# A change to a kernel

A Trainium2 kernel in Tile for eight cores. Each change is traced through the code before it is run; then its result is given, and at the end why.

## The inputs

From the reference program:

~~~python
kernel_name = 'mk_prb_d1_jaxref_r4_5e4d83'
~~~

The reference program's inputs, by name, type and shape, before any split over the cores:

~~~text
L0_attn_x: bfloat16 [2, 1024, 512]
L0_attn_Wq: bfloat16 [512, 512]
L0_attn_Wk: bfloat16 [512, 512]
L0_attn_Wv: bfloat16 [512, 512]
L0_attn_Wg: bfloat16 [512, 512]
L0_attn_Wo: bfloat16 [512, 512]
L0_attn_gamma: bfloat16 [512]
L0_attn_beta: bfloat16 [512]
L0_ffn_up_kernel: bfloat16 [512, 2048]
L0_ffn_up_bias: bfloat16 [2048]
L0_ffn_down_kernel: bfloat16 [2048, 512]
L0_ffn_down_bias: bfloat16 [512]
~~~

## The kernel

This version passes the check below. Parts that the changes do not touch are left out, as marked.

~~~python
from contextlib import ExitStack
import concourse.bass as bass
import concourse.tile as tile
from concourse import mybir
from concourse.libnrt import PhysicalAddress, get_dma_mask_from_physical, logical_to_physical_core_id
BF = mybir.dt.bfloat16
F32 = mybir.dt.float32
I16 = mybir.dt.int16
A = mybir.AluOpType
ACT = mybir.ActivationFunctionType
X = mybir.AxisListType.X
D = 512
EPS = 1e-5
_CORES8 = ("core_a", "core_b", "hbm")
def input_shard_spec():
    head = (("core_b", "hbm"), None)
    return {
        "L0_attn_Wq": head,
        "L0_attn_Wk": head,
        "L0_attn_Wv": head,
        "L0_attn_Wg": head,
        "L0_ffn_up_kernel": (None, _CORES8),
        "L0_ffn_down_kernel": (_CORES8, None),
        "L0_ffn_down_bias": (_CORES8,),
        "L0_attn_Wo": (_CORES8, None),
    }
def kernel(tc: tile.TileContext, ins: dict, outs: list) -> None:
# ... lines 28 to 30 left out
    V, S, P, T = nc.vector, nc.scalar, nc.gpsimd, nc.tensor
# ... lines 32 to 35 left out
    ):
        def mk(shape, dt, name):
            return sb.tile(shape, dt, name=name)
        wup = mk([128, 2, 8, 512], BF, "wup")
        wdn = mk([128, 2, 8, 512], BF, "wdn")
# ... lines 41 to 47 left out
        ) as cc:
# ... lines 49 to 55 left out
            def load_w(nm):
                nc.scalar.dma_start(out=wn[nm][:], in_=ins["L0_attn_W" + nm][:, :])
            xb = mk([128, 8, 512], BF, "xb")
            def load_x(n0, n1):
                nc.sync.dma_start(
                    out=xb[:, n0:n1, :],
                    in_=x[bass.ds(bidx, 1), 128 * n0:128 * n1, :].rearrange("o (n p) d -> p (o n) d", p=128),
                )
# ... lines 64 to 89 left out
            L = mk([128, 4, 32], BF, "Lmat")
# ... lines 91 to 103 left out
            P.affine_select(out=Lc[:], in_=Lc[:], compare_op=A.is_ge, fill=0.0, base=0,
                            pattern=[[-32, 4], [0, 32]], channel_multiplier=1)
            P.tensor_tensor(out=L[:], in0=L[:], in1=Lc[:], op=A.add)
            H = mk([128, 8], BF, "Hmat")
            P.memset(H[:], 1.0)
# ... lines 109 to 133 left out
            M = [mk([128, 32, 17], F32, f"M{i}") for i in range(2)]
            Ts = [mk([128, 32, 17], BF, f"T{i}") for i in range(2)]
            for i in range(2):
                V.memset(dfull[i][:, :, 16:17], 0.0)
                V.memset(M[i][:, :, 16:17], 0.0)
            def quant(pq, wt, G, tag, E):
                am = mk([128, G, 4], F32, tag + "am")
                g = G // len(pq)
                for k, part in enumerate(pq):
                    V.tensor_reduce(out=am[:, g * k:g * k + g], in_=part, axis=X, op=A.max, apply_absolute_value=True)
                    yield
                ab = mk([128, G, 4], BF, tag + "ab")
                V.tensor_scalar(out=ab[:], in0=am[:], scalar1=1e-30, scalar2=None, op0=A.max)
                yield
                sc4 = mk([128, G, 4], BF, tag + "sc4")
                V.tensor_scalar(out=sc4[:].bitcast(I16), in0=ab[:].bitcast(I16), scalar1=0x7F80, scalar2=None,
                                op0=A.bitwise_and)
                yield
                inv = mk([128, G, 4], BF, tag + "inv")
                V.tensor_scalar(out=inv[:].bitcast(I16), in0=sc4[:].bitcast(I16), scalar1=-1, scalar2=0x7F00 + 0x100,
                                op0=A.mult, op1=A.add)
                yield
                def over_rows(t):
                    return t[:].unsqueeze(2).to_broadcast([128, G, 32, 4])
                xs = mk([128, G, 32, 4], BF, tag + "xs")
                E["xs"].tensor_tensor(out=xs[:], in0=wt, in1=over_rows(inv), op=A.mult)
                yield
                pe = mk([128, G, 32, 4], BF, tag + "pe")
                V.tensor_scalar(out=pe[:].bitcast(I16), in0=xs[:].bitcast(I16), scalar1=0x7F80, scalar2=None,
                                op0=A.bitwise_and)
                yield
                V.tensor_scalar(out=xs[:].bitcast(I16), in0=xs[:].bitcast(I16), scalar1=1, scalar2=None,
                                op0=A.bitwise_or)
                yield
                V.tensor_scalar(out=pe[:], in0=pe[:], scalar1=1.0, scalar2=96.0, op0=A.max, op1=A.mult)
                yield
                E["as"].tensor_tensor(out=xs[:], in0=xs[:], in1=pe[:], op=A.add)
                yield
                E["as"].tensor_tensor(out=xs[:], in0=xs[:], in1=pe[:], op=A.subtract)
                yield
                V.tensor_scalar(out=xs[:], in0=xs[:], scalar1=6.0, scalar2=-6.0, op0=A.min, op1=A.max)
                yield
                sc = mk([128, G, 4], BF, tag + "sc")
                V.tensor_scalar(out=sc[:], in0=sc4[:], scalar1=0.25, scalar2=None, op0=A.mult)
                yield
                qf = mk([128, G, 128], BF, tag + "qf")
                E["qf"].tensor_tensor(out=qf[:].rearrange("p g (j b) -> p g j b", j=32), in0=xs[:],
                                in1=over_rows(sc), op=A.mult)
                yield qf
            def steps(g, n):
                for _ in range(n):
                    r = next(g)
                return r
            def evac(eng, out, in_):
                return S.copy(out=out, in_=in_) if eng is S else eng.tensor_copy(out, in_)
            wT = mk([128, 4, 4, 128], BF, "wT")
            wT_at = {"q": 0, "k": 1, "v": 2, "g": 3}
# ... lines 191 to 209 left out
            def w_mean(nm):
                sm = mk([128, 1], F32, "wsum" + nm)
                S.activation(out=junk[:], in_=wn[nm][:], func=ACT.Copy, accum_out=sm[:])
                mean[nm] = mk([128, 1], F32, "wnm" + nm)
                S.activation(out=mean[nm][:], in_=sm[:], func=ACT.Copy, scale=-1.0 / D)
            def shift(E, out, in_, col):
                if E is V:
                    V.tensor_scalar(out=out, in0=in_, scalar1=col, scalar2=None, op0=A.add)
                elif E is S:
                    S.activation(out=out, in_=in_, func=ACT.Identity, bias=col)
                else:
                    P.tensor_tensor(out=out, in0=in_, in1=col.to_broadcast([128, 512]), op=A.add)
            def w_centre(nm, E):
                shift(E, wc[nm][:], wn[nm][:], mean[nm][:])
            def w_transpose(nm):
                p_w = pw.tile([128, 4, 128], BF, name="p_w", tag="w")
                for kt in range(4):
                    T.transpose(p_w[:, kt, :], wc[nm][:, 128 * kt:128 * kt + 128], ident[:])
                psum["w" + nm] = p_w
            def w_evac(nm):
                S.activation(out=wT[:, :, wT_at[nm], :], in_=psum["w" + nm][:], func=ACT.Copy,
                             scale=-1.0 if nm == "g" else 1.0)
            def x_transpose(n0):
                p_x = pt.tile([128, 4, 2, 128], BF, name="p_x", tag="tr")
                for i in range(2):
                    for kt in range(4):
                        T.transpose(p_x[:, kt, i, :], xb[:, n0 + i, 128 * kt:128 * kt + 128], ident[:])
                psum["x", n0] = p_x
            def x_evac(n0, eng):
                evac(eng, xT[:, :, 128 * n0:128 * n0 + 256].rearrange("p k (i t) -> p k i t", i=2), psum["x", n0][:])
            def gram(n0):
                p_gm = pw.tile([128, 2, 129], F32, name="p_gm", tag="w")
                for i in range(2):
                    for kt in range(4):
                        xs = xT[:, kt, 128 * (n0 + i):128 * (n0 + i) + 128]
                        T.matmul(p_gm[:, i, 0:128], lhsT=xs, rhs=xs, start=kt == 0, stop=kt == 3)
                    for kt in range(4):
                        xs = xT[:, kt, 128 * (n0 + i):128 * (n0 + i) + 128]
                        T.matmul(p_gm[:, i, 128:129], lhsT=xs, rhs=onesm[:, 0:1], start=kt == 0, stop=kt == 3)
                psum["gm", n0] = p_gm
            def sums(n0):
                p_gm = pw.tile([128, 2, 129], F32, name="p_gm", tag="w")
                for i in range(2):
                    for kt in range(4):
                        xs = xT[:, kt, 128 * (n0 + i):128 * (n0 + i) + 128]
                        T.matmul(p_gm[:, i, 128:129], lhsT=xs, rhs=onesm[:, 0:1], start=kt == 0, stop=kt == 3)
                psum["gm", n0] = p_gm
            def sums_read(n0):
                V.tensor_copy(sx[:, n0:n0 + 2], psum["gm", n0][:, :, 128])
            def x_square(n0):
                for n in (n0, n0 + 1):
                    S.activation(out=junk[:], in_=xb[:, n, :], func=ACT.Square, scale=D ** -0.5, accum_out=ss[:, n:n + 1])
            def gram_read(n0):
                for i in range(2):
                    n = n0 + i
                    dj = mk([128, 128], F32, f"dj{n}")
                    V.scalar_tensor_tensor(out=dj[:], in0=psum["gm", n0][:, i, 0:128], scalar=1.0 / D, in1=ident[:],
                                           op0=A.mult, op1=A.mult, accum_out=ss[:, n:n + 1])
                V.tensor_copy(sx[:, n0:n0 + 2], psum["gm", n0][:, :, 128])
            def halves(hf):
                return slice(512 * hf, 512 * hf + 512), slice(4 * hf, 4 * hf + 4)
            lv = [mk([128, 4], F32, f"lv{hf}") for hf in range(2)]
            def rstd_a(hf):
                n4 = slice(4 * hf, 4 * hf + 4)
                V.scalar_tensor_tensor(out=m2[:, n4], in0=sx[:, n4], scalar=1.0 / (D * D), in1=sx[:, n4], op0=A.mult, op1=A.mult)
                V.scalar_tensor_tensor(out=ss[:, n4], in0=ss[:, n4], scalar=EPS, in1=m2[:, n4], op0=A.add, op1=A.subtract)
            def rstd_b(hf):
                n4 = slice(4 * hf, 4 * hf + 4)
                S.activation(out=lv[hf][:], in_=ss[:, n4], func=ACT.Ln)
                S.activation(out=rs[:, n4], in_=lv[hf][:], func=ACT.Exp, scale=-0.5)
            def rstd_c(hf):
                n4 = slice(4 * hf, 4 * hf + 4)
                V.scalar_tensor_tensor(out=rs2[:, n4], in0=rs[:, n4], scalar=32.0 ** -0.5, in1=rs[:, n4], op0=A.mult, op1=A.mult)
            def vg(n0):
                p_vg = pm.tile([128, 2, 256], F32, name="p_vg", tag="mm")
                for i in range(2):
                    n = n0 + i
                    for kt in range(4):
                        T.matmul(p_vg[:, i, :], lhsT=xT[:, kt, 128 * n:128 * n + 128],
                                 rhs=wT[:, kt, 2:4, :].rearrange("p a b -> p (a b)"), start=kt == 0, stop=kt == 3)
                psum["vg", n0] = p_vg
            def ez_read(n0):
                for n in (n0, n0 + 1):
                    S.activation(out=ez[:, n, :], in_=psum["vg", n0][:, n - n0, 128:256], func=ACT.Exp, scale=rs[:, n:n + 1])
            def vt_read(n0, E=V):
                for n in (n0, n0 + 1):
                    if E is S:
                        S.activation(out=vt[:, n, :], in_=psum["vg", n0][:, n - n0, 0:128], func=ACT.Copy, scale=rs2[:, n:n + 1])
                        continue
                    V.tensor_scalar(out=vt[:, n, :], in0=psum["vg", n0][:, n - n0, 0:128], scalar1=rs2[:, n:n + 1],
                                    scalar2=None, op0=A.mult)
            def gate_clamp(hf):
                _, n4 = halves(hf)
                V.tensor_scalar(out=ez[:, n4, :], in0=ez[:, n4, :], scalar1=1e18, scalar2=None, op0=A.min)
            def gate(hf):
                _, n4 = halves(hf)
                S.activation(out=gt[:, n4, :], in_=ez[:, n4, :], func=ACT.Ln, bias=1.0)
            def decay(hf):
                p_b = pq.tile([128, 512], F32, name="p_b", tag="q")
                for i in range(4):
                    T.matmul(p_b[:, 128 * i:128 * i + 128], lhsT=gt[:, 4 * hf + i, :],
                             rhs=L[:].rearrange("p a b -> p (a b)"), start=True, stop=True)
                p_h = pt.tile([128, 4, 8], F32, name="p_h", tag="tr")
                for i in range(4):
                    T.matmul(p_h[:, i, :], lhsT=gt[:, 4 * hf + i, :], rhs=H[:], start=True, stop=True)
                psum["b", hf] = p_b
                psum["h", hf] = p_h
            def en_read(hf):
                S.activation(out=en[:, halves(hf)[0]], in_=psum["b", hf][:], func=ACT.Exp, scale=1.0)
            def ep_read(hf):
                S.activation(out=ep[:, halves(hf)[0]], in_=psum["b", hf][:], func=ACT.Exp, scale=-1.0)
            def half_sums(hf):
                V.tensor_copy(hs[:, 32 * hf:32 * hf + 32], psum["h", hf][:].rearrange("p a b -> p (a b)"))
            ds = [mk([128, 16], F32, f"ds{hf}") for hf in range(2)]
            dd = [mk([128, 16], F32, f"dd{hf}") for hf in range(2)]
            def decay_sum(hf):
                hv = hs[:, 32 * hf:32 * hf + 32].rearrange("p (c t) -> p c t", t=2)
                if hf == 0:
                    V.tensor_tensor(out=ds[hf][:, 0:15], in0=hv[:, 0:15, 1], in1=hv[:, 1:16, 0], op=A.add)
                    V.tensor_copy(ds[hf][:, 15:16], hv[:, 15, 1:2])
                else:
                    V.tensor_tensor(out=ds[hf][:, 1:16], in0=hv[:, 0:15, 1], in1=hv[:, 1:16, 0], op=A.add)
                    V.tensor_copy(ds[hf][:, 0:1], hv[:, 0, 0:1])
            def decay_exp(hf):
                S.activation(out=dd[hf][:], in_=ds[hf][:], func=ACT.Exp, scale=-1.0)
            def decay_full(hf):
                P.tensor_copy(dfull[hf][:, :, 0:16], dd[hf][:].unsqueeze(1).to_broadcast([128, 32, 16]))
            def qk(nm, hf):
                sl, _ = halves(hf)
                pool, tag = {("k", 0): (pw, "w"), ("q", 0): (pw, "w"), ("k", 1): (pm, "mm"), ("q", 1): (pm, "mm")}[nm, hf]
                p_qk = pool.tile([128, 512], F32, name="p_qk", tag=tag)
                for kt in range(4):
                    T.matmul(p_qk[:], lhsT=wT[:, kt, wT_at[nm], :], rhs=xT[:, kt, sl], start=kt == 0, stop=kt == 3)
                psum[nm, hf] = p_qk
            def qk_read(nm, hf):
                sl, _ = halves(hf)
                dst, e = (k1, en) if nm == "k" else (q1, ep)
                V.scalar_tensor_tensor(out=dst[:, sl], in0=e[:, sl], scalar=1e30, in1=psum[nm, hf][:],
                                       op0=A.min, op1=A.mult)
            def k_transpose(hf):
                p_kt = pt.tile([128, 4, 128], BF, name="p_kt", tag="tr")
                for i in range(4):
                    n = 4 * hf + i
                    T.transpose(p_kt[:, i, :], k1[:, 128 * n:128 * n + 128], ident[:])
                psum["kt", hf] = p_kt
            def k_evac(hf, E=S):
                evac(E, kt_[:, halves(hf)[1], :], psum["kt", hf][:])
            mvo = mk([128, 2, 2], F32, "mvo")
# ... lines 358 to 361 left out
            def own_sum(i):
                t, k = i // 2, i % 2
                S.activation(out=junk[:], in_=xo[:, t, :], func=(ACT.Copy, ACT.Square)[k], scale=(1.0 / D, D ** -0.5)[k],
                             accum_out=mvo[:, k, t:t + 1])
            def own_bn(t):
                st = mk([128, 6], F32, f"bst{t}")
                mv = mk([128, 2], F32, f"bmv{t}")
                V.bn_stats(out=st[:], in_=xo[:, t, :])
                V.bn_aggr(out=mv[:], in_=st[:])
                V.tensor_copy(mvo[:, 0, t:t + 1], mv[:, 0:1])
                V.scalar_tensor_tensor(out=mvo[:, 1, t:t + 1], in0=mv[:, 0:1], scalar=mv[:, 0:1], in1=mv[:, 1:2],
                                       op0=A.mult, op1=A.add)
            def own_stats():
                P.tensor_tensor(out=veo[:], in0=mvo[:, 0, :], in1=mvo[:, 0, :], op=A.mult)
                P.tensor_tensor(out=veo[:], in0=mvo[:, 1, :], in1=veo[:], op=A.subtract)
                P.tensor_scalar(out=veo[:], in0=veo[:], scalar1=EPS, scalar2=None, op0=A.add)
                P.tensor_tensor(out=rso[:], in0=veo[:], in1=nhalf[:], op=A.pow)
                P.tensor_tensor(out=nmr[:], in0=mvo[:, 0, :], in1=rso[:], op=A.mult)
                P.tensor_scalar(out=nmr[:], in0=nmr[:], scalar1=-1.0, scalar2=None, op0=A.mult)
            xn = [mk([128, 4, 32, 4], BF, f"xn{t}") for t in range(2)]
            def own_norm(t, E=V):
                src = xo[:, t, :].rearrange("p (k b j) -> p k j b", j=32, b=4)
                m, r = mvo[:, 0, t:t + 1], rso[:, t:t + 1]
                if E is V:
                    V.tensor_scalar(out=xn[t][:], in0=src, scalar1=m, scalar2=r, op0=A.subtract, op1=A.mult)
                elif E is S:
                    S.activation(out=xn[t][:], in_=src, func=ACT.Identity, scale=r, bias=nmr[:, t:t + 1])
                else:
                    dev = mk([128, 512], F32, f"dev{t}")
                    P.tensor_tensor(out=dev[:], in0=xo[:, t, :], in1=m.to_broadcast([128, 512]), op=A.subtract)
                    P.tensor_tensor(out=xn[t][:], in0=dev[:].rearrange("p (k b j) -> p k j b", j=32, b=4),
                                    in1=r.unsqueeze(2).unsqueeze(3).to_broadcast([128, 4, 32, 4]), op=A.mult)
            def own_transpose(t):
                p_x = pt.tile([128, 4, 128], BF, name="p_xn", tag="tr")
                for i in range(4):
                    T.transpose(p_x[:, i, :], xn[t][:, i].rearrange("p a b -> p (a b)"), ident[:])
                psum["xn", t] = p_x
            def own_evac(t, eng):
                evac(eng, xnT[:, :, 128 * t:128 * t + 128], psum["xn", t][:])
            ub = mk([128, 16], F32, "ub")
            ubp = mk([8, 2, 32, 4], BF, "ubp")
            def ub_pack(E=P):
                E.tensor_copy(ubp[:], ubr[:].rearrange("p (h b j) -> p h j b", j=32, b=4))
            def vectors():
                p_g = pt.tile([128, 24], BF, name="p_g", tag="tr")
                for fh in range(2):
                    T.transpose(p_g[:, 8 * fh:8 * fh + 8], ubp[:, fh].rearrange("p a b -> p (a b)"), ident[0:8, 0:8])
                T.transpose(p_g[:, 16:24], gbr[:], ident[0:8, 0:8])
                psum["vec"] = p_g
            def vectors_read():
                p_g = psum["vec"]
                V.tensor_copy(ub[:], p_g[:, 0:16])
                V.tensor_copy(gf[:], p_g[:, 16:20])
                V.tensor_copy(gb[:, :, 0:2].rearrange("p c t -> p t c"), p_g[:, 16:24].rearrange("p (t c) -> p t c", t=2))
# ... lines 416 to 418 left out
            def wo_transpose():
                p_w = pt.tile([128, 4, 64], BF, name="p_wo", tag="tr")
                for ct in range(4):
                    T.transpose(p_w[:, ct, :], wo_n[:, 128 * ct:128 * ct + 128], ident[0:64, 0:64])
                psum["wo"] = p_w
            def wo_evac(eng):
                evac(eng, woT[:], psum["wo"][:])
            def wo_gamma(E):
                E.tensor_tensor(out=wop[:, 0:4, :], in0=woT[:], in1=gf[:].unsqueeze(2).to_broadcast([128, 4, 64]), op=A.mult)
            def const_rows():
                psum["cb"] = pt.tile([128, 64], F32, name="p_cb", tag="tr")
                for ct in range(4):
                    T.matmul(psum["cb"][:], lhsT=gb[:, ct, :], rhs=woT[:, ct, :], start=ct == 0, stop=False)
                T.matmul(psum["cb"][:], lhsT=sel[:], rhs=dbr[:], start=False, stop=True)
            def const_rows_read(E):
                evac(E, wop[:, 4, :], psum["cb"][:])
            def wo_send():
                inc = cc.remote_dma_broadcast_einops(woR[:], wop[:].rearrange("p a b -> p (a b)"),
                                                     remote_sem=cc.sems[5], repeat="R p c -> S p R c")
                cc.wait_inc(cc.sems[5], inc, acquire=[woR[:]])
            hT = mk([128, 16, 256], BF, "hT")
            def up(fh, g):
                p_u = pm.tile([128, 2, 256], F32, name="p_u", tag="mm")
                for k in range(2):
                    for i in range(4):
                        T.matmul(p_u[:, k, :], lhsT=wup[:, fh, 2 * g + k, 128 * i:128 * i + 128], rhs=xnT[:, i, :],
                                 start=i == 0, stop=i == 3)
                psum["u", fh, g] = p_u
            def gelu(fh, g):
                for k in range(2):
                    r = 2 * g + k
                    S.activation(out=hT[:, 2 * r + fh, :], in_=psum["u", fh, g][:, k, :], func=ACT.Gelu_apprx_tanh,
                                 bias=ub[:, 8 * fh + r:8 * fh + r + 1])
            dnq = [mk([128, 512], BF, f"dnq{ch}") for ch in range(2)]
            d_qf = [None, None]
            wt_dn = mk([128, 8, 32, 4], BF, "wt_dn")
            dn_src, qd = [], []
            def dn_transpose():
                p_dn = pq.tile([128, 8, 128], BF, name="p_dn", tag="q")
                dn_src.append(p_dn[:].rearrange("p g (b j) -> p g b j", j=32))
                for dq in range(4):
                    for fh in range(2):
                        T.transpose(p_dn[:, 2 * dq + fh, :], dn_n[:, fh, 128 * dq:128 * dq + 128], ident[:])
                for ch in range(2):
                    qd.append(quant([dn_src[0][:, 4 * ch:4 * ch + 4]], wt_dn[:, 4 * ch:4 * ch + 4], 4, f"d{ch}", ({"xs": P, "as": V, "qf": P}, {"xs": P, "as": V, "qf": P})[ch]))
            def dn_copy():
                for ch in range(2):
                    S.copy(out=wt_dn[:, 4 * ch:4 * ch + 4].rearrange("p g j b -> p g b j"),
                           in_=dn_src[0][:, 4 * ch:4 * ch + 4])
            def dn_back(ch):
                pb = pt.tile([128, 2, 256], BF, name="pb_dn", tag="tr")
                for fh in range(2):
                    for dq in range(2):
                        T.transpose(pb[:, fh, 128 * dq:128 * dq + 128], d_qf[ch][:, 2 * dq + fh, :], ident[:])
                psum["pd", ch] = pb
            def dn_pack(ch, E=S):
                evac(E, dnq[ch][:], psum["pd", ch][:].rearrange("p a b -> p (a b)"))
            def dn_send(ch):
                inc = cc.remote_dma_broadcast_einops(wdn[:, ch], dnq[ch][:], remote_sem=cc.sems[1 + ch],
                                                     repeat="R p c -> S p R c")
                cc.wait_inc(cc.sems[1 + ch], inc, acquire=[wdn[:, ch]])
            res = mk([128, 2, 512], BF, "res")
            wt_up = mk([128, 8, 32, 4], BF, "wt_up")
            up_src = []
            qu, u_qf = [None, None], [None, None]
            def up_transpose(nh):
                p_up = pq.tile([128, 4, 128], BF, name="p_up", tag="q")
                for kt in range(4):
                    T.transpose(p_up[:, kt, :], up_n[:, kt, 128 * nh:128 * nh + 128], ident[:])
                up_src.append(p_up[:].rearrange("p g (b j) -> p g b j", j=32))
                qu[nh] = quant([up_src[-1]], wt_up[:, 4 * nh:4 * nh + 4], 4, f"u{nh}", ({"xs": V, "as": V, "qf": P}, {"xs": V, "as": P, "qf": P})[nh])
                src[nh] = up_src[-1]
            src = [None, None]
            def up_copy(nh):
                S.copy(out=wt_up[:, 4 * nh:4 * nh + 4].rearrange("p g j b -> p g b j"), in_=src[nh])
            upq = mk([128, 2, 4, 32, 4], BF, "upq")
            pb_up = [None, None]
            def up_back(nh):
                pb_up[nh] = pt.tile([128, 4, 128], BF, name="pb_up", tag="tr")
                for kt in range(4):
                    T.transpose(pb_up[nh][:, kt, :], u_qf[nh][:, kt, :], ident[:])
            def up_pack(nh, eng):
                evac(eng, upq[:, nh].rearrange("p k j b -> p k b j"), pb_up[nh][:].rearrange("p k (b j) -> p k b j", j=32))
            def up_send(nh):
                inc_u = cc.remote_dma_broadcast_einops(
                    wup[:, nh], upq[:, nh].rearrange("p i j b -> p (i j b)"), remote_sem=cc.sems[3 + nh],
                    repeat="R p c -> S p R c")
                cc.wait_inc(cc.sems[3 + nh], inc_u, acquire=[wup[:, nh]])
            def chunks(hf):
                for c in range(16 * hf, 16 * hf + 16):
                    for h in range(4):
                        yield c, c // 4, c % 4, slice(32 * (c % 4), 32 * (c % 4) + 32), slice(32 * h, 32 * h + 32), h
            def after(ins, done):
                tc.add_manual_dep(ins.ins, done.ins.name, mybir.DependencyInfo(
                    mybir.DependencyClass.Sync, mybir.DependencyReason.DATA),
                    reason="row tiles of one bank in turn")
            def scores(hf, done=()):
                done = list(done)
                for c, n, s, sp, hp, h in chunks(hf):
                    cs = slice(32 * c, 32 * c + 32)
                    m = T.matmul(GL[sp, h, 0, n, :], lhsT=k1[hp, cs], rhs=q1[hp, cs], start=True, stop=True)
                    if n == 4 * hf:
                        for d in done:
                            after(m, d)
            def states(hf):
                for c, n, s, sp, hp, h in chunks(hf):
                    T.matmul(GL[hp, s, 1, n, :], lhsT=kt_[sp, n, hp], rhs=vt[sp, n, hp], start=True, stop=True)
            def states_read(hf, E=S):
                if hf == 0:
                    evac(E, M[0][:, :, 0:16].rearrange("p v (n s) -> p s n v", s=4), GL[:, :, 1, 0:4])
                else:
                    o = M[1][:, :, 1:17].rearrange("p v (n s) -> p s n v", s=4)
                    evac(E, o[:, 0:3], GL[:, 0:3, 1, 4:8])
                    evac(E, o[:, 3, 0:3], GL[:, 3, 1, 4:7])
            def scan(hf):
                if hf:
                    V.tensor_copy(M[1][:, :, 0], Ts[0][:, :, 15])
                V.tensor_tensor_scan(out=Ts[hf][:].rearrange("p a b -> p (a b)"),
                                     data0=M[hf][:].rearrange("p a b -> p (a b)"),
                                     data1=dfull[hf][:].rearrange("p a b -> p (a b)"), initial=0.0,
                                     op0=A.add, op1=A.mult)
            def mask(hf):
                n4 = slice(4 * hf, 4 * hf + 4)
                V.copy_predicated(Asb[:, :, n4], cmask[:, 0:4].unsqueeze(1).to_broadcast([128, 4, 4, 32]),
                                  GL[:, :, 0, n4])
            def intra(hf):
                for c, n, s, sp, hp, h in chunks(hf):
                    T.matmul(GL[hp, s, 0, n, :], lhsT=vt[sp, n, hp], rhs=Asb[sp, h, n, :],
                             start=n == 0, stop=False)
            def marker():
                p_k = pt.tile([128, 1], F32, name="p_k", tag="tr")
                tc.keep_in_program_order(
                    T.matmul(p_k[:], lhsT=onesm[:], rhs=onesm[:, 0:1], start=True, stop=True))
                psum["mark"] = p_k
            def marker_read():
                mark = mk([1, 1], F32, "mark")
                return S.copy(out=mark[:], in_=psum["mark"][0:1, :])
            def inter(hf, marked):
                for c, n, s, sp, hp, h in chunks(hf):
                    if c == 0:
                        continue
                    st = Ts[0][hp, :, c - 1] if hf == 0 else Ts[1][hp, :, c - 16]
                    m = T.matmul(GL[hp, s, 0, n, :], lhsT=st, rhs=q1[hp, 32 * c:32 * c + 32], start=False,
                                 stop=n == 7)
                    if c <= 4:
                        after(m, marked)
            y = [mk([128, 8, 2, 32], BF, f"y{i}") for i in range(2)]
            def y_read(i, E):
                evac(E, y[i][:].rearrange("p n s t -> p s n t"), GL[:, 2 * i:2 * i + 2, 0, :])
            def y_send():
                inc_y = 0
                for i in range(2):
                    inc_y += cc.remote_dma_broadcast_einops(
                        yr[:, :, 64 * i:64 * i + 64], y[i][:].rearrange("p n s t -> p (n s t)"),
                        remote_sem=cc.sems[0], rearrange="R p (S t) -> S p R t")
                cc.wait_inc(cc.sems[0], inc_y, acquire=[yr[:]])
            def gelu_table():
                S.preload_act_table_set("gelu_apprx_tanh_and_others")
# ... lines 577 to 579 left out
            ry = mk([128, 2], F32, "ry")
            att = mk([128, 2, 512], F32, "att")
            def y_square(E=V):
                if E is S:
                    S.activation(out=ysq[:], in_=yr[:], func=ACT.Square)
                else:
                    E.tensor_tensor(out=ysq[:], in0=yr[:], in1=yr[:], op=A.mult)
            def y_sums():
                p_s = pt.tile([128, 2, 2], F32, name="p_s", tag="tr")
                for t in range(2):
                    for k, src in enumerate((yr, ysq)):
                        for j in range(4):
                            T.matmul(p_s[:, k, t:t + 1], lhsT=src[:, 4 * t + j, :], rhs=onesm[:, 0:1], start=j == 0, stop=j == 3)
                psum["ps"] = p_s
            e2 = mk([128, 2], F32, "e2")
            def y_eps():
                P.tensor_scalar(out=e2[:], in0=veo[:], scalar1=EPS, scalar2=None, op0=A.mult)
            def y_var():
                p_s = psum["ps"]
                V.tensor_copy(ms[:], p_s[:])
                V.scalar_tensor_tensor(out=var[:], in0=ms[:, 0, :], scalar=-1.0 / (D * D), in1=ms[:, 0, :], op0=A.mult, op1=A.mult)
                V.scalar_tensor_tensor(out=var[:], in0=ms[:, 1, :], scalar=1.0 / D, in1=var[:], op0=A.mult, op1=A.add)
                V.tensor_tensor(out=var[:], in0=var[:], in1=e2[:], op=A.add)
            def y_rstd():
                P.tensor_tensor(out=ry[:], in0=var[:], in1=nhalf[:], op=A.pow)
            yrow = mk([128, 2, 128], BF, "yrow")
            def y_cols():
                P.tensor_scalar(out=ycol[:, :, 0], in0=ms[:, 0, :], scalar1=-1.0 / D, scalar2=None, op0=A.mult)
                P.tensor_tensor(out=ycol[:, :, 1], in0=var[:], in1=ry[:], op=A.mult)
            def y_rows():
                p_r = pt.tile([128, 2, 128], BF, name="p_r", tag="tr")
                for t in range(2):
                    T.transpose(p_r[:, t, :], ycol[:, t, :], ident[:])
                psum["rt"] = p_r
            def y_rows_read():
                V.tensor_copy(yrow[:], psum["rt"][:])
            def attn(t):
                psum["o", t] = po.tile([128, 512], F32, name=f"p_o{t}")
                for j in range(4):
                    T.matmul(psum["o", t][:], lhsT=yr[:, 4 * t + j, :], rhs=woR[:, :, 64 * j:64 * j + 64], start=j == 0, stop=False)
            def attn_fin(t):
                T.matmul(psum["o", t][:], lhsT=yrow[:, t, :], rhs=woR[:, :, 256:320], start=False, stop=True)
            def attn_read(t):
                V.scalar_tensor_tensor(out=att[:, t, :], in0=psum["o", t][:], scalar=ry[:, t:t + 1], in1=xo[:, t, :],
                                       op0=A.mult, op1=A.add)
            def part(ch, z):
                c0 = 256 * ch + (128 if z == "b" else 0)
                return c0 % 256, slice(c0, c0 + (128 if z else 256))
            def down(ch, t, z=""):
                if ("d", ch, t) not in psum:
                    psum["d", ch, t] = (pm.tile([128, 256], F32, name="p_d", tag="mm") if (ch, t) in ((0, 1), (1, 1))
                                        else po.tile([128, 256], F32, name=f"p_d{ch}{t}"))
                o, cs = part(ch, z)
                ps = slice(o, o + cs.stop - cs.start)
                for r in range(8):
                    for fh in range(2):
                        w0 = 256 * fh + o
                        T.matmul(psum["d", ch, t][:, ps], lhsT=hT[:, 2 * r + fh, 128 * t:128 * t + 128],
                                 rhs=wdn[:, ch, r, w0:w0 + cs.stop - cs.start], start=r == 0 and fh == 0,
                                 stop=r == 7 and fh == 1)
            def result(ch, t, z=""):
                o, cs = part(ch, z)
                V.tensor_tensor(out=res[:, t, cs], in0=psum["d", ch, t][:, o:o + cs.stop - cs.start], in1=att[:, t, cs], op=A.add)
            with (
                tc.manual_schedule(engines={mybir.EngineType.PE, mybir.EngineType.DVE, mybir.EngineType.Activation, mybir.EngineType.Pool}),
                ExitStack() as stack,
            ):
                def psum_pools(*names):
                    return [stack.enter_context(tc.psum_pool(name=nm, bufs=n)) for nm, n in names]
                pw, pq = psum_pools(("pw", 2), ("pq", 2))
                p_dummy = pm.tile([128, 512], F32, name="p_dummy", tag="mm")
                for _ in range(7):
                    T.matmul(p_dummy[:], lhsT=warm[:, 0:128], rhs=warm[:], start=True, stop=True)
                w_mean("g")
                w_mean("v")
                w_centre("g", V)
                w_transpose("g")
                w_mean("k")
                x_transpose(0)
                x_square(0)
                w_centre("k", V)
# ... lines 661 to 676 left out
                up_transpose(1)
                rstd_a(0)
                w_transpose("q")
                up_copy(1)
                vg(2)
                x_evac(6, V)
                rstd_b(0)
                steps(qu[1], 1)
                w_evac("q")
                gram(6)
                rstd_c(0)
                own_sum(0)
                steps(qu[1], 3)
                wo_transpose()
                vt_read(2)
                own_sum(3)
                vg(0)
                gram_read(6)
                wo_evac(S)
                ez_read(2)
                steps(qu[1], 1)
                gram(4)
                ez_read(0)
                steps(qu[1], 3)
                vg(4)
                vt_read(0, S)
                gate_clamp(0)
                steps(qu[1], 2)
                own_sum(2)
                gram_read(4)
                up_transpose(0)
                gate(0)
                rstd_a(1)
                vg(6)
                steps(qu[0], 1)
                rstd_b(1)
                ez_read(4)
                rstd_c(1)
                ub_pack(V)
                decay(0)
                steps(qu[0], 3)
                up_copy(0)
                vectors()
                w_transpose("k")
                steps(qu[1], 2)
                qk("q", 0)
                ez_read(6)
                vectors_read()
                u_qf[1] = steps(qu[1], 1)
                half_sums(0)
                w_evac("k")
                gate_clamp(1)
                ep_read(0)
                steps(qu[0], 1)
                qk("k", 0)
                decay_sum(0)
                wo_gamma(P)
                gate(1)
                steps(qu[0], 3)
                vt_read(4, S)
                const_rows()
                qk_read("q", 0)
                up_back(1)
                decay_exp(0)
                en_read(0)
                qk("q", 1)
                decay_full(0)
                const_rows_read(V)
                steps(qu[0], 2)
                up_pack(1, S)
                own_sum(1)
                decay(1)
                up_send(1)
                qk_read("k", 0)
                wo_send()
                dn_transpose()
                en_read(1)
                own_stats()
                steps(qu[0], 2)
                k_transpose(0)
                half_sums(1)
                dn_copy()
                decay_sum(1)
                vt_read(6)
                k_evac(0)
                steps(qd[1], 1)
                qk("k", 1)
                decay_exp(1)
                y_eps()
                own_norm(1, S)
                own_norm(0)
                u_qf[0] = steps(qu[0], 1)
                steps(qd[0], 1)
                own_transpose(0)
                ep_read(1)
                own_transpose(1)
                own_evac(0, V)
                decay_full(1)
                stack.close()
                (pg,) = psum_pools(("pg", 1))
                GL = pg.tile([128, 4, 2, 8, 32], F32, name="GL")
                scores(0)
                own_evac(1, S)
                qk_read("q", 1)
                states(0)
                gelu_table()
                up_back(0)
                steps(qd[0], 3)
                up(1, 2)
                qk_read("k", 1)
                steps(qd[0], 1)
                states_read(0, V)
                up_pack(0, S)
                k_transpose(1)
                up(1, 1)
                gelu(1, 2)
                up_send(0)
                mask(0)
                k_evac(1)
                steps(qd[1], 3)
                scores(1)
                gelu(1, 1)
                steps(qd[0], 3)
                states(1)
                steps(qd[1], 1)
                up(1, 3)
                steps(qd[0], 2)
                states_read(1)
                steps(qd[1], 3)
                up(1, 0)
                gelu(1, 3)
                steps(qd[0], 2)
                mask(1)
                d_qf[0] = steps(qd[0], 1)
                up(0, 0)
                gelu(1, 0)
                steps(qd[1], 2)
                intra(0)
                intra(1)
                gelu(0, 0)
                steps(qd[1], 2)
                marker()
                scan(0)
                dn_back(0)
                d_qf[1] = steps(qd[1], 1)
                marked = marker_read()
                up(0, 1)
                dn_pack(0)
                dn_send(0)
                scan(1)
                up(0, 2)
                gelu(0, 1)
                inter(0, marked)
                gelu(0, 2)
                inter(1, marked)
                dn_back(1)
                y_read(0, S)
                up(0, 3)
                y_read(1, S)
                dn_pack(1)
                y_send()
                stack.close()
                (po,) = psum_pools(("po", 1))
                gelu(0, 3)
                dn_send(1)
                down(0, 1)
                y_square()
                y_sums()
                attn(0)
                y_var()
                y_rstd()
                down(1, 1)
                y_cols()
                y_rows()
                attn(1)
                y_rows_read()
                attn_fin(1)
                attn_fin(0)
                attn_read(1)
                down(1, 0)
                result(1, 1)
                result(0, 1)
                attn_read(0)
                down(0, 0)
                result(1, 0)
                result(0, 0)
            for arm in tc.SwitchCoreId([mybir.EngineType.Pool, mybir.EngineType.SP], n=128):
                first = arm.logical - arm.logical % 8
                r = arm.logical % 8
                dst = PhysicalAddress.from_phys(logical_to_physical_core_id(first))
                for k, (c0, w, t, p0, p1) in enumerate(((256, 256, 1, 0, 128), (0, 256, 1, 0, 128), (256, 256, 0, 0, 128), (0, 256, 0, 0, 64), (0, 256, 0, 64, 128))):
                    cs, ps = slice(c0, c0 + w), slice(p0, p1)
                    if r:
                        cc.remote_dma(gath[ps, r, t, cs], res[ps, t, cs], remote_sem=cc.sems[6 + k],
                                      pid=dst.pnc, routing_id=dst.rid,
                                      dma_engine_mask=get_dma_mask_from_physical(int(arm), dst.phys))
                    else:
                        inc = sum(get_dma_mask_from_physical(logical_to_physical_core_id(first + o), dst.phys).bit_count()
                                  for o in range(1, 8))
                        nc.sync.dma_start(out=out[t, p0:p1, cs], in_=res[ps, t, cs])
                        cc.wait_inc(cc.sems[6 + k], inc, acquire=[gath[ps, 1:8, t, cs]])
                        nc.sync.dma_start(out=out[t, 128:1024, cs].rearrange("(r p) d -> p r d", p=128)[ps],
                                          in_=gath[ps, 1:8, t, cs])
~~~

## The check

Each version is built for the chip and then run in the instruction-level simulator with its race detector on. The run must end, and the outputs must be finite and agree with the reference within bounds. A version can fail by a data race, a semaphore race, a deadlock, NaN or inf, wrong values, a read of memory that it has not written, or a refusal by the build. The simulator fills memory that was never written with NaN and refuses most reads of bytes that still belong to an earlier tile. Tile gives a tile its slot at its first write; tiles of one tag take their slots in the order in which the code first writes them, while other ready work may be reordered; a deadlock over slots is found when the kernel is built.

## Change 1, to the kernel above

~~~diff
--- before.py
+++ after.py
@@ -614,7 +614,7 @@
             def y_rows_read():
                 V.tensor_copy(yrow[:], psum["rt"][:])
             def attn(t):
-                psum["o", t] = po.tile([128, 512], F32, name=f"p_o{t}")
+                psum["o", t] = (pm.tile([128, 512], F32, name="p_o", tag="mm") if t in () else po.tile([128, 512], F32, name=f"p_o{t}"))
                 for j in range(4):
                     T.matmul(psum["o", t][:], lhsT=yr[:, 4 * t + j, :], rhs=woR[:, :, 64 * j:64 * j + 64], start=j == 0, stop=False)
             def attn_fin(t):
@@ -622,24 +622,18 @@
             def attn_read(t):
                 V.scalar_tensor_tensor(out=att[:, t, :], in0=psum["o", t][:], scalar=ry[:, t:t + 1], in1=xo[:, t, :],
                                        op0=A.mult, op1=A.add)
-            def part(ch, z):
-                c0 = 256 * ch + (128 if z == "b" else 0)
-                return c0 % 256, slice(c0, c0 + (128 if z else 256))
-            def down(ch, t, z=""):
-                if ("d", ch, t) not in psum:
-                    psum["d", ch, t] = (pm.tile([128, 256], F32, name="p_d", tag="mm") if (ch, t) in ((0, 1), (1, 1))
+            def down(ch, t, fh):
+                opens = ("d", ch, t) not in psum
+                if opens:
+                    psum["d", ch, t] = (pm.tile([128, 256], F32, name="p_d", tag="mm") if (ch, t) in ((0, 0), (1, 0))
                                         else po.tile([128, 256], F32, name=f"p_d{ch}{t}"))
-                o, cs = part(ch, z)
-                ps = slice(o, o + cs.stop - cs.start)
                 for r in range(8):
-                    for fh in range(2):
-                        w0 = 256 * fh + o
-                        T.matmul(psum["d", ch, t][:, ps], lhsT=hT[:, 2 * r + fh, 128 * t:128 * t + 128],
-                                 rhs=wdn[:, ch, r, w0:w0 + cs.stop - cs.start], start=r == 0 and fh == 0,
-                                 stop=r == 7 and fh == 1)
-            def result(ch, t, z=""):
-                o, cs = part(ch, z)
-                V.tensor_tensor(out=res[:, t, cs], in0=psum["d", ch, t][:, o:o + cs.stop - cs.start], in1=att[:, t, cs], op=A.add)
+                    T.matmul(psum["d", ch, t][:], lhsT=hT[:, 2 * r + fh, 128 * t:128 * t + 128],
+                             rhs=wdn[:, ch, r, 256 * fh:256 * fh + 256], start=opens and r == 0, stop=not opens and r == 7)
+            def result(ch, t):
+                cs = slice(256 * ch, 256 * ch + 256)
+                V.tensor_tensor(out=res[:, t, cs], in0=psum["d", ch, t][:], in1=att[:, t, cs], op=A.add)
+                nc.scalar.dma_start(out=out[t, 0:128, cs], in_=res[:, t, cs])
             with (
                 tc.manual_schedule(engines={mybir.EngineType.PE, mybir.EngineType.DVE, mybir.EngineType.Activation, mybir.EngineType.Pool}),
                 ExitStack() as stack,
@@ -744,11 +738,11 @@
                 const_rows_read(V)
                 steps(qu[0], 2)
                 up_pack(1, S)
+                wo_send()
                 own_sum(1)
                 decay(1)
                 up_send(1)
                 qk_read("k", 0)
-                wo_send()
                 dn_transpose()
                 en_read(1)
                 own_stats()
@@ -761,15 +755,15 @@
                 k_evac(0)
                 steps(qd[1], 1)
                 qk("k", 1)
+                u_qf[0] = steps(qu[0], 1)
                 decay_exp(1)
-                y_eps()
                 own_norm(1, S)
                 own_norm(0)
-                u_qf[0] = steps(qu[0], 1)
                 steps(qd[0], 1)
                 own_transpose(0)
                 ep_read(1)
                 own_transpose(1)
+                y_eps()
                 own_evac(0, V)
                 decay_full(1)
                 stack.close()
@@ -782,34 +776,34 @@
                 gelu_table()
                 up_back(0)
                 steps(qd[0], 3)
-                up(1, 2)
                 qk_read("k", 1)
                 steps(qd[0], 1)
+                up(1, 2)
                 states_read(0, V)
                 up_pack(0, S)
                 k_transpose(1)
-                up(1, 1)
-                gelu(1, 2)
                 up_send(0)
                 mask(0)
+                gelu(1, 2)
+                up(1, 1)
+                steps(qd[1], 3)
                 k_evac(1)
-                steps(qd[1], 3)
+                steps(qd[0], 3)
                 scores(1)
+                steps(qd[1], 1)
                 gelu(1, 1)
-                steps(qd[0], 3)
                 states(1)
-                steps(qd[1], 1)
-                up(1, 3)
+                up(1, 0)
                 steps(qd[0], 2)
                 states_read(1)
                 steps(qd[1], 3)
-                up(1, 0)
-                gelu(1, 3)
+                up(1, 3)
+                gelu(1, 0)
                 steps(qd[0], 2)
                 mask(1)
                 d_qf[0] = steps(qd[0], 1)
                 up(0, 0)
-                gelu(1, 0)
+                gelu(1, 3)
                 steps(qd[1], 2)
                 intra(0)
                 intra(1)
@@ -820,51 +814,55 @@
                 dn_back(0)
                 d_qf[1] = steps(qd[1], 1)
                 marked = marker_read()
-                up(0, 1)
+                up(0, 2)
                 dn_pack(0)
                 dn_send(0)
                 scan(1)
-                up(0, 2)
-                gelu(0, 1)
                 inter(0, marked)
                 gelu(0, 2)
                 inter(1, marked)
-                dn_back(1)
+                up(0, 1)
                 y_read(0, S)
-                up(0, 3)
                 y_read(1, S)
-                dn_pack(1)
                 y_send()
                 stack.close()
                 (po,) = psum_pools(("po", 1))
+                down(0, 1, 1)
+                gelu(0, 1)
+                down(0, 0, 1)
+                y_square()
+                attn(0)
+                y_sums()
+                dn_back(1)
+                y_var()
+                up(0, 3)
+                dn_pack(1)
+                y_rstd()
+                attn(1)
                 gelu(0, 3)
                 dn_send(1)
-                down(0, 1)
-                y_square()
-                y_sums()
-                attn(0)
-                y_var()
-                y_rstd()
-                down(1, 1)
                 y_cols()
+                down(0, 0, 0)
+                down(0, 1, 0)
                 y_rows()
-                attn(1)
                 y_rows_read()
                 attn_fin(1)
                 attn_fin(0)
                 attn_read(1)
-                down(1, 0)
-                result(1, 1)
+                down(1, 1, 1)
                 result(0, 1)
                 attn_read(0)
-                down(0, 0)
+                down(1, 1, 0)
+                result(0, 0)
+                down(1, 0, 1)
+                result(1, 1)
+                down(1, 0, 0)
                 result(1, 0)
-                result(0, 0)
             for arm in tc.SwitchCoreId([mybir.EngineType.Pool, mybir.EngineType.SP], n=128):
                 first = arm.logical - arm.logical % 8
                 r = arm.logical % 8
                 dst = PhysicalAddress.from_phys(logical_to_physical_core_id(first))
-                for k, (c0, w, t, p0, p1) in enumerate(((256, 256, 1, 0, 128), (0, 256, 1, 0, 128), (256, 256, 0, 0, 128), (0, 256, 0, 0, 64), (0, 256, 0, 64, 128))):
+                for k, (c0, w, t, p0, p1) in enumerate(((0, 256, 1, 0, 128), (0, 256, 0, 0, 128), (256, 256, 1, 0, 128), (256, 256, 0, 0, 64), (256, 256, 0, 64, 128))):
                     cs, ps = slice(c0, c0 + w), slice(p0, p1)
                     if r:
                         cc.remote_dma(gath[ps, r, t, cs], res[ps, t, cs], remote_sem=cc.sems[6 + k],
@@ -873,7 +871,6 @@
                     else:
                         inc = sum(get_dma_mask_from_physical(logical_to_physical_core_id(first + o), dst.phys).bit_count()
                                   for o in range(1, 8))
-                        nc.sync.dma_start(out=out[t, p0:p1, cs], in_=res[ps, t, cs])
                         cc.wait_inc(cc.sems[6 + k], inc, acquire=[gath[ps, 1:8, t, cs]])
                         nc.sync.dma_start(out=out[t, 128:1024, cs].rearrange("(r p) d -> p r d", p=128)[ps],
                                           in_=gath[ps, 1:8, t, cs])
~~~

### Trace

1. Hunks in order.
 - `attn`: a conditional with `t in ()`.
 - `down`: one `fh` per call. The PSUM tiles of tag "mm" become (0,0) and (1,0); (0,1) and (1,1) go to `po`.
 - `result`: whole 256-column slices, plus `nc.scalar.dma_start` of `res` into `out[t, 0:128, cs]`.
 - `wo_send` moves ahead of `up_send(1)`; `u_qf[0]` moves up and `y_eps` moves down.
 - `up`/`gelu`/quant steps are reordered (tag "mm", `hT`).
 - Tail: `dn_back(1)`, `y_sums` (tag "tr"), `attn` and the split `down` calls are interleaved.
 - Gather: new order over `cc.sems[6..10]`; the sync DMA of core 0's own rows is removed.

2. `attn`. `t in ()` is False for 0 and 1, so the tiles remain `p_o0` and `p_o1` in `po`. With `p_d01` and `p_d11` that makes four names with `bufs` 1, so four banks. Before, the names were `p_o0`, `p_o1`, `p_d10`, `p_d00`, also four. `GL` is 4·2·8·32·4 = 8192 bytes, four banks, closed before `po` opens. The space is unchanged.

3. Accumulation flags in `down`. Does the second call clear the first half?
 - For `down(0, 1, 1)`: the key is absent, so `opens` is True; r=0 has start True, r=1..7 have start False, and stop is False throughout.
 - For `down(0, 1, 0)`: `opens` is False, so start is False for all eight; r=7 has stop True.
 - Sixteen matmuls therefore have exactly one start, as in the old loop.
 - Between the halves other groups open: `p_d00`, `p_o0`, `p_s`, `p_u`, `p_o1`. The Trainium skill's PSUM page says a starting matmul clears written-bits over its own 2 KiB bank and quadrants only. PSUM tiles are padded to a bank, so no live tile shares the bank of `p_d01` or `p_d00`. The partial sums survive.

4. Operands. The old `w0` with `z=""` was 256·fh + 0 and the width was 256; the new slice is `256 * fh:256 * fh + 256`. The `lhsT` index `2 * r + fh` is unchanged. The values are the same sum in another order.

5. Is each `hT` column written before it is read? `gelu(1, g)` now comes in order g = 2, 1, 0, 3, all before `down(0, 1, 1)`. `gelu(0, g)` comes as 0, 2, 1, 3, with `gelu(0, 3)` ahead of `down(0, 0, 0)`. Each `gelu` follows its own `up`: `up(1,2)`, `up(1,1)`, `up(1,0)`, `up(1,3)`, `up(0,0)`, `up(0,2)`, `up(0,1)`, `up(0,3)`. All sixteen r, fh pairs are covered.

6. Tag "mm" slots. The `bufs` of `pm` is in left-out lines; take two, A and B. The sequence is q1 (A), k1 (B), u12 (A), u11 (B), u10 (A), u13 (B), u00 (A), u02 (B), u01 (A), p_d00 (B), u03 (A), p_d10 (B or A).
 - u12 needs `qk_read("q", 1)`, traced earlier; u11 needs `qk_read("k", 1)`, also earlier.
 - u10 needs `gelu(1, 2)`; u13 needs `gelu(1, 1)`; u00 needs `gelu(1, 0)`; u02 needs `gelu(1, 3)`; u01 needs `gelu(0, 0)`. Each stands above its successor.
 - p_d00 needs `gelu(0, 2)`, above; u03 needs `gelu(0, 1)`, placed between `down(0, 1, 1)` and `down(0, 0, 1)`.
 - Strict rotation would have p_d10 wait for p_d00, read by `result(0, 0)`, which precedes `down(1, 0, 1)`. The other slot needs `gelu(0, 3)`, earlier still.
 No wait points forward in program order, so no cycle forms.

7. Tag "tr". The new order is marker, dn_back(0), p_s, dn_back(1), p_r. Even with one slot the reads are in time: `marker_read` before `dn_back(0)`, `dn_pack(0)` before `y_sums`, `y_var` before the write of `dn_back(1)`? The text has `dn_back(1)` before `y_var`. With one slot PE would wait there for DVE's `y_var`, which needs from PE only `y_sums`, already issued. Nothing in `y_var` needs a later PE instruction.

8. Correction to step 7: under one slot the release of p_s lies later in the text than the next first write. The other engine reaches it anyway by run time, but whether the builder accepts such a form is not shown. The old code held p_u of `up(0, 2)` while `dn_back(0)` awaited `dn_pack(0)`, which says nothing of `bufs`. With two slots, which the eight-bank budget suggests (4 for pw/pq or `GL`, 4 for pm and pt), dn_back(1) takes the slot of dn_back(0), released by `dn_pack(0)` long before. p_r takes that of p_s, released by `y_var`, above it.

9. Remote sends. Does `wo_send` run before `wop` is filled? `wo_gamma(P)` writes `wop[:, 0:4]` and `const_rows_read(V)` writes `wop[:, 4]`; both stand above the new position. It uses `cc.sems[5]`, `up_send(1)` uses `cc.sems[4]`: separate counts.
 `dn_send(1)` now follows `y_rstd` on Pool, which depends on every core's y. Every core issues `y_send` before it, so no core waits for a send that sits behind its own wait. `down(0, …, 1)` needs `dn_send(0)`, issued before `y_send`.

10. Generators: `quant` yields 13 times. qu[0] in the moved region: 1+3+1+3+2+2+1 = 13. qd[0]: 1+3+1+3+2+2+1 = 13. qd[1]: 1+3+1+3+2+2+1 = 13. The last step, the one that yields `qf`, is still the one assigned to `u_qf[0]`, `d_qf[0]`, `d_qf[1]`, each before its `back`. `y_eps` reads `veo`, finished by `own_stats`, and precedes `y_var`.

11. Tail reads. `attn_fin(1)`, `attn_fin(0)`, then `attn_read(1)` before `result(0, 1)`, and `attn_read(0)` before `result(0, 0)`; `att` is written first for each t. `y_rows` follows `y_cols`, which follows `y_rstd`. `down(1, …)` starts after `dn_send(1)`, with `acquire=[wdn[:, ch]]`.

12. `inter` against `intra`: bank s gets row tile s in `intra` and row tile h in `inter`. The fence is `after(m, marked)`, retained; `up(0, 1)` moving behind it changes no `GL` bank.

13. New output DMA. It runs on all eight cores; before, only r = 0 wrote rows 0 to 127. Would eight cores collide? The code gathers through `gath` on the first core and writes the whole of `out` there, which fits an `out` per core; the definition is left out. On core 0 the rows 0:128 and 128:1024 are disjoint, and the four (t, cs) pieces are disjoint. The DMA reads `res` after the DVE write by Tile's tracking, with no cast or PSUM operand. No later ACT work waits behind it.

14. Gather: five pieces still cover both t and both column halves; sems 6 to 10 have the same k on sender and receiver, and `inc` does not depend on the piece. The order matches the `result` order.

15. Weighing: no fault found. The riskiest new access is the accumulation left open across other groups, made safe by `start=opens and r == 0` with one bank per tile. The residual doubt is the all-core write to `out` and the unseen `bufs`. A pass is forecast.

Verdict before the run: it passes the check (chance of passing: 86 in 100).

### Result

The version passed the check.

## Why change 1 passed

A near version deadlocked:

~~~text
concourse.bass_interp.DeadlockException: Deadlock detected!
Tile p_u_1437 (needed by I-1438, InstMatmult from kernel.py::444) is waiting for a slot of tag 'mm' of pool 'pm' (bufs=2); all of that tag's slots are held by p_d_1384, p_d_1416.
If the tiles on a line above must be live at the same time, raise bufs= for their tag or give some of them another tag.
Core 0, ins I-1439, InstMatmult from kernel.py::444 deadlocked waiting for instruction I-1438, InstMatmult from kernel.py::444 to start in instruction I-1439
Core 0, ins I-1440, InstMatmult from kernel.py::444 deadlocked waiting for instruction I-1439, InstMatmult from kernel.py::444 to start in instruction I-1440
[cut]
~~~

From that version to this one (the hunks that bear on the fault; 5 others are left out):

~~~diff
--- before.py
+++ after.py
@@ -626,6 +626,6 @@
                 opens = ("d", ch, t) not in psum
                 if opens:
-                    psum["d", ch, t] = (po.tile([128, 256], F32, name=f"p_d{ch}{t}") if (ch, t) in ((1, 1), (1, 0))
-                                        else pm.tile([128, 256], F32, name="p_d", tag="mm"))
+                    psum["d", ch, t] = (pm.tile([128, 256], F32, name="p_d", tag="mm") if (ch, t) in ((0, 0), (1, 0))
+                                        else po.tile([128, 256], F32, name=f"p_d{ch}{t}"))
                 for r in range(8):
                     T.matmul(psum["d", ch, t][:], lhsT=hT[:, 2 * r + fh, 128 * t:128 * t + 128],
@@ -831,37 +828,40 @@
                 stack.close()
                 (po,) = psum_pools(("po", 1))
-                down(1, 1, 0)
-                gelu(1, 3)
-                down(1, 0, 0)
-                down(0, 0, 0)
+                down(0, 1, 1)
+                gelu(0, 1)
+                down(0, 0, 1)
                 y_square()
                 attn(0)
                 y_sums()
+                dn_back(1)
+                y_var()
+                up(0, 3)
+                dn_pack(1)
+                y_rstd()
+                attn(1)
+                gelu(0, 3)
+                dn_send(1)
+                y_cols()
+                down(0, 0, 0)
                 down(0, 1, 0)
-                y_var()
-                attn(1)
-                y_rstd()
-                y_cols()
-                up(1, 0)
                 y_rows()
-                gelu(1, 0)
                 y_rows_read()
                 attn_fin(1)
                 attn_fin(0)
                 attn_read(1)
-                down(0, 1, 1)
+                down(1, 1, 1)
+                result(0, 1)
                 attn_read(0)
-                down(0, 0, 1)
-                result(0, 1)
+                down(1, 1, 0)
+                result(0, 0)
                 down(1, 0, 1)
-                result(0, 0)
-                down(1, 1, 1)
+                result(1, 1)
+                down(1, 0, 0)
                 result(1, 0)
-                result(1, 1)
             for arm in tc.SwitchCoreId([mybir.EngineType.Pool, mybir.EngineType.SP], n=128):
                 first = arm.logical - arm.logical % 8
                 r = arm.logical % 8
                 dst = PhysicalAddress.from_phys(logical_to_physical_core_id(first))
-                for k, (c0, w, t, p0, p1) in enumerate(((0, 256, 1, 0, 128), (0, 256, 0, 0, 128), (256, 256, 0, 0, 128), (256, 256, 1, 0, 64), (256, 256, 1, 64, 128))):
+                for k, (c0, w, t, p0, p1) in enumerate(((0, 256, 1, 0, 128), (0, 256, 0, 0, 128), (256, 256, 1, 0, 128), (256, 256, 0, 0, 64), (256, 256, 0, 64, 128))):
                     cs, ps = slice(c0, c0 + w), slice(p0, p1)
                     if r:
~~~

The place most open to failure is the tail, where `down` keeps a PSUM tile live between its `fh` halves while `up(0, 3)` still needs tag "mm" of `pm`. The tag has two slots, as the message prints. When `up(0, 3)` opens, one slot holds the tile of `down(0, 0, 1)`. The other held the tile of `up(0, 1)`, which `gelu(0, 1)` reads; that call stands above `down(0, 0, 1)` in the code and needs no later PE instruction. What keeps this right is the line `if (ch, t) in ((0, 0), (1, 0))` together with the order of the calls: p_d01 sits in `po`, and `down(1, 0, 1)` opens only after `gelu(0, 3)`.

The near version put every pair except (1, 1) and (1, 0) in "mm". Its `down(0, 0, 0)` and `down(0, 1, 0)` took both slots, the p_d_1384 and p_d_1416 of the message. `up(1, 0)` followed, the only `up` after both, so it is p_u_1437. The two tiles are freed by `result(0, 0)` and `result(0, 1)`, after the second halves `down(0, 0, 1)` and `down(0, 1, 1)`. Those halves stand later on the PE queue and read the two `hT` columns that `gelu(1, 0)` makes from that same `up`. This is a cycle.

The rule, that a tile waits while its tag's slots are all live, is the message's. The split accumulation is also sound: each `down` tile has one `start` and shares its bank with no other live tile, and written-bits are cleared only in that bank, per the Trainium skill's PSUM page.

The trace in hindsight. The forecast was right, and step 6 decided it: its slot sequence and releases recount correctly.
Step 7 is false: "`marker_read` before `dn_back(0)`". In the code `dn_back(0)` stands above `marked = marker_read()`.
Step 8 is false: "held p_u of `up(0, 2)` while `dn_back(0)` awaited `dn_pack(0)`". In the old order `dn_pack(0)` stands before `up(0, 2)`, and it reads what `dn_back(0)` wrote.
Step 6 assumed two slots for "mm", which the near message confirms. Step 8 guessed two for "tr", whose count is not printed. Step 13 rested on the left-out definition of `out`. The pass shows that the simulator finds no deadlock and no race there; it settles nothing about the chip.

To carry over. When an accumulation is split into halves with other work between them, count the slots of its tag held across the gap, and check that any tile opened in the gap can get a slot without a later half having run.
